# A change to a kernel

A Trainium2 kernel in raw Bass. Each change is traced through the code before it is run; then its result is given, and at the end why.

## The inputs

The reference program's inputs, by name, type and shape:

~~~text
x: float32 [100000, 64]
src: int32 [50000]
dst: int32 [50000]
edge_type_8: int32 [50000]
node_type_4: int32 [100000]
L0_gnn_k_lin: float32 [4, 64, 64]
L0_gnn_q_lin: float32 [4, 64, 64]
L0_gnn_v_lin: float32 [4, 64, 64]
L0_gnn_a_lin: float32 [4, 64, 64]
L0_gnn_rel_att: float32 [8, 64, 64]
L0_gnn_rel_msg: float32 [8, 64, 64]
L0_gnn_rel_pri: float32 [8]
L0_gnn_skip: float32 [4]
L1_gnn_proj_cosim: float32 [64, 64]
L1_gnn_W_ffn: float32 [64, 64]
L1_gnn_b_ffn: float32 [64]
L2_gnn_W0: float32 [64, 128]
L2_gnn_b0: float32 [128]
L2_gnn_W1: float32 [128, 64]
L2_gnn_b1: float32 [64]
L3_gnn_Wq: float32 [64, 64]
L3_gnn_bq: float32 [64]
L3_gnn_Wk: float32 [64, 64]
L3_gnn_bk: float32 [64]
L3_gnn_Wv: float32 [64, 64]
L3_gnn_bv: float32 [64]
L3_gnn_Wo: float32 [64, 64]
L3_gnn_bo: float32 [64]
L3_gnn_Wf: float32 [64, 64]
L3_gnn_bf: float32 [64]
L3_gnn_gamma: float32 [64]
L3_gnn_beta: float32 [64]
~~~

## The kernel

This version passes the check below. Parts that the changes do not touch are left out, as marked.

~~~python
from contextlib import ExitStack
import numpy as np
import concourse.bass as bass
from concourse import mybir
P = 128
D = 64
NODES = 100000
EDGES = 50000
GE = 512
TU = GE // P
U = 3
NG = -(-EDGES // (GE * U)) * U
EP = NG * GE
CH = EP // P
GN = 1024
RN = GN // P
NP = NG * GN
PADN = NODES
TW = 68
FAR = 8388608.0
# ... lines 21 to 27 stand in the diff
I32 = mybir.dt.int32
BF16 = mybir.dt.bfloat16
# ... lines 30 to 49 left out
class Step:
# ... lines 51 to 54 left out
    def on(self):
        return not isinstance(self.n, int) or 0 <= self.n < NG
    def first(self):
        return isinstance(self.n, int) and self.n == 0
# ... lines 59 to 61 left out
def wait(eng, sem, value, passed=None):
    if isinstance(value, int) and value <= 0:
        return
    eng.wait_ge(sem, value)
    if passed is not None and not isinstance(value, int):
        eng.sem_inc(passed, 1)
class Chain:
    def __init__(self, eng, sem, step, per):
        self.eng, self.sem, self.base, self.per, self.i = eng, sem, step.n * per, per, 0
    def link(self, ins):
        self.i += 1
        assert self.i <= self.per
        ins.then_inc(self.sem, 1)
        self.eng.wait_ge(self.sem, self.base + self.i)
    def put(self, ins):
        self.i += 1
        assert self.i <= self.per
        ins.then_inc(self.sem, 1)
# ... lines 80 to 85 left out
        self.rows = rows
        self.sum = sb(f"{name}_sum", [P, rows], F32)
        self.cent = sb(f"{name}_cent", [P, rows, D], F32)
        self.sq = sb(f"{name}_sq", [P, rows, D], F32)
        self.ss = sb(f"{name}_ss", [P, rows], F32)
        self.std = sb(f"{name}_std", [P, rows], F32)
        self.rstd = sb(f"{name}_rstd", [P, rows], F32)
        self.centered = sem(f"{name}_centered")
        self.squared = sem(f"{name}_squared")
# ... lines 95 to 97 left out
    def over(self, small):
        return small[:, :].unsqueeze(2).broadcast_to([P, self.rows, D])
# ... lines 100 to 130 left out
    def __init__(self, s, name, rows=RN):
        self.rows = rows
        self.sum, self.ss, self.std, self.rstd = [s.sb(f"{name}_{n}", [P, rows]) for n in ("sum", "ss", "std", "rstd")]
        self.sq = s.sb(f"{name}_sq", [P, rows, D])
        self.squared, self.summed, self.rooted, self.inverted = [
            s.sem(f"{name}_{n}") for n in ("squared", "summed", "rooted", "inverted")]
    def over(self, small):
        return small[:, :].unsqueeze(2).broadcast_to([P, self.rows, D])
# ... lines 139 to 152 left out
class Scope:
# ... lines 154 to 160 left out
    def sb(self, name, shape, dt=F32):
        return self.ctx.enter_context(self.nc.sbuf_tensor(f"{self.tag}_{name}", shape, dt))
    def ps(self, name, shape, dt=F32):
        return self.ctx.enter_context(self.nc.psum_tensor(f"{self.tag}_ps_{name}", shape, dt))
    def sem(self, name):
        self.used.append(self.nc.alloc_semaphore(f"{self.tag}_s_{name}"))
        return self.used[-1]
# ... lines 168 to 171 left out
def edge_rows(table, at, width=D):
# ... lines 173 to 179 left out
def build(nc, x, node_type, src_idx, dst_idx, etype_row, dst_row, chunk_id, edge_id, consts, weights, out):
# ... lines 181 to 189 left out
    e.SD = dram("sd", [EP, D])
    e.U2 = dram("u2", [EP + NP, D])
# ... lines 192 to 196 left out
    e.same_next = dram("same_next", [EP])
# ... lines 198 to 201 left out
    with ExitStack() as ctx:
        keep = Scope(nc, ctx, "keep")
        e.pe_passed, e.sp_passed, e.pool_passed = [keep.sem(f"{n}_passed") for n in ("pe", "sp", "pool")]
        e.cst = keep.sb("consts", [P, CONST_W])
        e.wts = keep.sb("weights", [P, WEIGHT_W])
# ... lines 207 to 213 stand in the diff
        e.a_pair = keep.sb("a_pair", [P, 2, D])
        e.msg_twice = keep.sb("msg_twice", [P, 4, 2, D])
        e.bias_h, e.bias_m = keep.sb("bias_h", [P, TU, 2, D], BF16), keep.sb("bias_m", [P, TU, 2, D], BF16)
        e.ones3 = keep.sb("ones3", [P, P], BF16)
        e.w1_pair = keep.sb("w1_pair", [P, 2, D])
# ... lines 219 to 224 left out
        e.gate = keep.sb("gate", [P, CH])
        e.idx1 = keep.sb("idx1", [P, CH], I32)
        e.idxsd = keep.sb("idxsd", [P, CH], I32)
        e.idx2 = keep.sb("idx2", [P, CH], I32)
# ... lines 229 to 239 left out
def tables(nc, e, dst_row, chunk_id, edge_id, src_idx, dst_idx, node_type, consts, weights):
    UT = 9
    NB = -(-CH // P)
    with ExitStack() as ctx:
# ... lines 244 to 251 left out
        rows = s.sb("rows", [P, P + 1])
# ... lines 253 to 266 left out
        loaded, chain, turned, carried, stored, back = [s.sem(n) for n in
# ... lines 268 to 272 left out
        with nc.Block() as block:
# ... lines 274 to 316 left out
            def _(v):
# ... lines 318 to 320 left out
                def link(ins):
                    n[0] += 1
                    ins.then_inc(chain, 1)
                    v.wait_ge(chain, n[0])
# ... lines 325 to 351 left out
                link(v.tensor_tensor(e.W["wob"], e.W["wob"], e.W["bf_64"], ALU.add))
                link(v.tensor_tensor(e.W["wob"][:, D:P], e.W["wob"][:, D:P], e.W["beta_64"], ALU.add))
# ... lines 354 to 368 left out
                def exact_thirds(to, half, bias):
                    link(v.tensor_copy(left[:, :], bias))
                    link(v.memset(total[:, :], 0.0))
                    for third in range(3):
                        link(v.tensor_copy(piece[:, :], left[:, :]))
                        link(v.tensor_copy(wide[:, :], piece[:, :]))
                        link(v.tensor_tensor(left[:, :], left[:, :], wide[:, :], ALU.subtract))
                        link(v.scalar_tensor_tensor(out=total[:, :], in0=wide[:, :], scalar=e.C["ident"][:, third:third + 1],
                                                    in1=total[:, :], op0=ALU.mult, op1=ALU.add))
# ... lines 378 to 384 stand in the diff
                    if st.on():
                        v.wait_ge(x_in[st.s], 16 * (st.k + 1))
                        wait(v, row_out[st.s], 16 * st.k)
                        v.tensor_copy(row[st.s][:, :, 0:D], xin[st.s][:, :, :]).then_inc(copied, 1)
                        v.tensor_copy(row[st.s][:, :, D], types[:, bass.ds(st.n * RN, RN)]).then_inc(typed, 1)
# ... lines 390 to 420 left out
        self.s, self.e, self.first, self.count = s, e, first, count
        slots = lambda name, n=U: [s.sb(f"d{name}_{i}", [P, RN, D]) for i in range(n)]
        one = lambda name: s.sb(f"d{name}", [P, RN, D])
        self.xin, self.x2, self.c2, self.h2, self.x3, self.h3, self.x4 = [
            slots(n) for n in ("x", "x2", "c2", "h2", "x3", "h3", "x4")]
        self.c3 = slots("c3", 2)
        self.hx, self.f1 = one("hx"), one("f1")
# ... lines 428 to 431 left out
        self.ps_m, self.ps_h = s.ps("dm", [P, RN, 2, D]), s.ps("dh", [P, RN, 2, D])
# ... lines 433 to 440 left out
        self.rows = lambda b: b.unsqueeze(1).broadcast_to([P, RN, D])
    def on(self, b):
        return 0 <= b.n < self.count
# ... lines 444 to 469 left out
        e, d, f, f1, g = self.e, st, st.back(2), st.back(3), st.back(4)
# ... lines 471 to 530 left out
        e, d, f, g, d1, f1 = self.e, st, st.back(2), st.back(4), st.back(1), st.back(3)
# ... lines 532 to 621 left out
def dense(nc, e, count):
    with ExitStack() as ctx:
# ... lines 624 to 626 left out
        XU = 6
        early = [b for b in range(NG) if b not in LATE]
        xd = [s.sb(f"xd{i}", [P, TU, TW]) for i in range(XU)]
        gathered, xd_out = s.sems("g", XU), s.sems("xdo", XU)
# ... lines 631 to 676 left out
def scores(nc, e):
    with ExitStack() as ctx:
# ... lines 679 to 685 left out
        ht = s.sb("ht", [P, 4, GE])
# ... lines 687 to 689 left out
        prod = s.sb("prod", [D, GE])
# ... lines 691 to 693 left out
        ps_t = s.ps("t", [P, 4, GE])
        ps_q, ps_kv, ps_r, ps_l = s.ps("q", [P, GE]), s.ps("kv", [P, GE]), s.ps("r", [D, GE]), s.ps("l", [P, TU])
        nrm = s.norm("n", R)
        gathered, et_in, h_out, xd_in, v_out = [s.sems(n) for n in ("g", "et", "ho", "xd", "vo")]
# ... lines 698 to 701 left out
        h_done, hx_done, turned, ht_kept, q_ready, kv_ready = [
            s.sem(n) for n in ("h", "hx", "tu", "hk", "q", "kv")]
        q_used, r_ready, kv_kept, prod_done, l_ready, l_kept = [s.sem(n) for n in ("qu", "rr", "kvk", "pd", "lr", "lk")]
        ptr_c = s.sem("ptr")
        with nc.Block() as block:
# ... lines 707 to 841 left out
            def _(pe):
# ... lines 843 to 880 left out
                wait(pe, l_kept, NG)
                wait(pe, type_kept, NG)
                for b in range(NB):
                    n = min(P, CH - b * P)
                    pe.transpose(ps_t[0:n, b, 0:P], lmajor[:, b * P:b * P + n], e.C["ident"])
                    m = pe.transpose(ps_t[0:n, b, P:2 * P], tmajor[:, b * P:b * P + n], e.C["ident"])
                m.then_inc(l_turned, 1)
def softmax(nc, e):
# ... lines 889 to 894 stand in the diff
        carried = s.sb("carried", [1, P + 1])
# ... lines 896 to 898 left out
        ps_a, ps_b, ps_c = s.ps("a", [1, P]), s.ps("b", [1, P]), s.ps("c", [P, 1])
        loaded, stored, chain, p_ready, iot = s.sem("loaded"), s.sem("stored"), s.sem("chain"), s.sem("pr"), s.sem("iot")
        local, turned, row_done, back, alpha_done = [s.sem(n) for n in ("local", "turned", "row", "back", "alpha")]
        max_done = s.sem("maxd")
        with nc.Block() as block:
# ... lines 904 to 909 stand in the diff
            @block.gpsimd
# ... lines 911 to 913 left out
            def _(a):
                a.wait_ge(max_done, 1)
                a.activation(m[:, :], lg[:, :], ACT.Exp).then_inc(p_ready, 1)
# ... lines 917 to 929 left out
            def _(v):
                n = [0]
                def link(ins):
                    n[0] += 1
                    ins.then_inc(chain, 1)
                    v.wait_ge(chain, n[0])
                def seg_scan(i, val, pre, x, is_max):
                    rev = slice(None, None, -1 if i % 2 else 1)
                    same = e.segn if i % 2 else e.segc
# ... lines 939 to 961 left out
                    else:
                        link(v.scalar_tensor_tensor(out=val[:, :], in0=pre[:, :], scalar=carry[:, 0:1], in1=val[:, :],
# ... lines 964 to 969 stand in the diff
                v.tensor_tensor(lg[:, :], lg[:, :], a1[:, :], ALU.subtract).then_inc(max_done, 1)
                v.wait_ge(p_ready, 1)
# ... lines 972 to 993 left out
def attend(nc, e):
    with ExitStack() as ctx:
        s = Scope(nc, ctx, "at")
        slots = lambda name, shape, dt=F32: [s.sb(f"{name}{i}", shape, dt) for i in range(U)]
        vin, al, same, dty = [slots(n, [P, GE]) for n in ("v", "al", "same", "dty")]
# ... lines 999 to 1008 left out
        ps_t = s.ps("t", [P, GE])
        nrm = s.norm("n", TU)
        v_in, et_in, al_in, same_in, dty_in, xd_in, h_out, xh_out = [
            s.sems(n) for n in ("v", "et", "al", "sa", "dt", "xd", "ho", "xho")]
        vx_done, m_ready, am_done, agg_done, aggx_done, y_ready, x1_kept, h_done, turned, kept = [
            s.sem(n) for n in ("vx", "mr", "am", "ag", "agx", "yr", "x1", "h", "tu", "kept")]
        with nc.Block() as block:
# ... lines 1016 to 1118 left out
            def _(pe):
                def body(st):
# ... lines 1121 to 1127 left out
                    if f.on():
                        ps = ps_y[f.n % 2]
# ... lines 1130 to 1138 left out
                    if d.on():
                        wait(pe, vx_done, d.n + 1, e.pe_passed)
                        wait(pe, am_done, d.n - (U - 1), e.pe_passed)
                        for r in range(4):
                            m = pe.matmul(ps_m[d.s][:, :], e.msg_twice[:, r, :, :].rearrange("p a f -> p (a f)"), vx[d.s][:, r, :],
# ... lines 1144 to 1185 stand in the diff
        with nc.Block() as block:
            @block.gpsimd
            def _(pool):
                def body(st):
                    wait(pool, turned, st.n - (U - 1), e.pool_passed)
                    wait(pool, sq1, st.n - (U - 1), e.pool_passed)
# ... lines 1192 to 1194 left out
            def _(sp):
                def body(st):
# ... lines 1197 to 1202 left out
                    if b.on():
                        wait(sp, b_kept, b.n + 1, e.sp_passed)
                        sp.dma_start(edge_rows(e.SD, pos(b) * GE), sdr[b.s][:, :, :]).then_inc(sd_out[b.s], 16)
                run_groups(sp, body, U, 4)
                for i in range(U):
                    wait(sp, sd_out[i], 16 * (NG // U), e.sp_passed)
            @block.vector
            def _(v):
                v.memset(nacc[D:P, :, :], 0.0).then_inc(cleared, 1)
                def body(st):
# ... lines 1213 to 1243 stand in the diff
                    n[0] += 1
                    ins.then_inc(fin, 1)
                    v.wait_ge(fin, n[0])
                v.wait_ge(sq1, NG)
                v.wait_ge(sq2, NG)
# ... lines 1249 to 1253 left out
                v.wait_ge(c_kept, NG)
                link(v.tensor_scalar(e.gate[:, :], e.gate[:, :], scale[:, 0:1], -5.0, ALU.mult, ALU.max))
                v.tensor_scalar(e.gate[:, :], e.gate[:, :], 5.0, None, ALU.min).then_inc(clip_done, 1)
                v.wait_ge(gate_done, 1)
                v.tensor_tensor(e.gate[:, :], e.gate[:, :], e.has[:, :], ALU.mult)
            @block.scalar
# ... lines 1260 to 1268 stand in the diff
                        a.activation(junk_s[:, :, :], hs[st.s][:, :, :], ACT.Square,
                                     accum_out=nacc[:, 0, bass.ds(st.n, 1)]).then_inc(sq1, 1)
                    if b.on():
                        a.wait_ge(b_ready, b.n + 1)
                        wait(a, sd_out[b.s], 16 * b.k)
                        a.copy(sdr[b.s][:, :, :], ps_b[:, :, :]).then_inc(b_kept, 1)
                    if st.on():
                        a.wait_ge(hb_done, st.n + 1)
                        wait(a, sq2, st.n)
# ... lines 1278 to 1285 stand in the diff
                a.activation(nsq[:, :], ps_n[:, :], ACT.Sqrt).then_inc(rooted, 1)
                a.wait_ge(clip_done, 1)
                a.activation(e.gate[:, :], e.gate[:, :], ACT.Exp).then_inc(gate_done, 1)
            @block.tensor
            def _(pe):
                def body(st):
# ... lines 1292 to 1299 stand in the diff
                            m = pe.transpose(ps_b[:, u, :], sd[b.s][:, u * P:(u + 1) * P], e.C["ident"][0:D, 0:D])
                        m.then_inc(b_ready, 1)
# ... lines 1302 to 1326 stand in the diff
        x1 = [s.sb(f"x1{i}", [D, GE]) for i in range(U)]
        agg = [s.sb(f"agg{i}", [D, GE]) for i in range(U)]
# ... lines 1329 to 1331 left out
        ps_t, ps_x = [s.ps(f"t{i}", [D, GE]) for i in range(U)], [s.ps(f"x{i}", [P, TU, D]) for i in range(U)]
        ps_f = s.ps("f", [D, GE])
        nrm = s.norm("n", TU)
        gathered, same_in, x1_in, x2_out, h2_out = [s.sems(n) for n in ("g", "sa", "x1", "x2", "h2")]
        gm_done, turned, agg_done, f_ready, relu_done, x2_done, x_ready, h_done = [
            s.sem(n) for n in ("gm", "tu", "ag", "fr", "rd", "xd", "xr", "hd")]
        with nc.Block() as block:
            @block.gpsimd
# ... lines 1340 to 1346 stand in the diff
                def body(st):
                    b = st.back(1)
                    if b.on():
                        wait(sp, agg_done, b.n - (U - 1), e.sp_passed)
                        sp.dma_start(same[b.s][:, :], over_parts(e.same_prev, b.n * GE, D)).then_inc(same_in[b.s], 16)
                    b = st.back(3)
                    if b.on():
                        wait(sp, x2_done, b.n - (U - 1), e.sp_passed)
                        sp.dma_start(x1[b.s][:, :], e.XH1[D:P, bass.ds(b.n * GE, GE)]).then_inc(x1_in[b.s], 16)
# ... lines 1356 to 1421 left out
            def _(pe):
                def body(st):
# ... lines 1424 to 1435 left out
                    if x.on():
                        wait(pe, x2_done, x.n + 1, e.pe_passed)
                        wait(pe, nrm.centered, x.n - (U - 1), e.pe_passed)
                        for u in range(TU):
                            m = pe.transpose(ps_x[x.s][:, u, :], x2[x.s][:, u * P:(u + 1) * P], e.C["ident"][0:D, 0:D])
                        m.then_inc(x_ready, 1)
                run_groups(pe, body, U, 5)
# ... lines 1443 to 1450 stand in the diff
        x2 = [s.sb(f"x2{i}", [D, GE]) for i in range(U)]
# ... lines 1452 to 1457 left out
        ps_t = [s.ps(f"t{i}", [D, GE]) for i in range(U)]
        ps_o, ps_1, ps_2, ps_x, ps_h = (s.ps("o", [D, GE]), s.ps("h1", [P, GE]), s.ps("h2", [D, GE]),
                                        s.ps("x", [P, TU, D]), s.ps("h", [P, GE]))
        last = s.sb("last", [P, CH])
        nrm = s.norm("n", TU)
        gathered, own_in, same_in, x2_in, h_out, xh_out = [s.sems(n) for n in ("g", "own", "sa", "x2", "ho", "xo")]
        t_ready, o_ready, agg_done, hh_done, h1_ready, hid_done, h2_ready, x3_done = [
            s.sem(n) for n in ("tr", "or", "ag", "hh", "h1", "hid", "h2", "x3")]
        x_ready, x_kept, h_done, hx_turned, kept, last_done = [s.sem(n) for n in ("xr", "xk", "hd", "ht", "kp", "ld")]
        with nc.Block() as block:
            @block.gpsimd
# ... lines 1469 to 1475 stand in the diff
                def body(st):
                    if st.on():
                        i, at = st.s, st.n * GE
                        wait(sp, o_ready, st.n - (U - 1), e.sp_passed)
                        sp.dma_start(own[i][:, :, :], edge_rows(e.U2, at)).then_inc(own_in[i], 16)
                        wait(sp, agg_done, st.n - (U - 1), e.sp_passed)
                        sp.dma_start(same[i][:, :], over_parts(e.same_prev, at, D)).then_inc(same_in[i], 16)
# ... lines 1483 to 1594 left out
def heads(nc, e):
    with ExitStack() as ctx:
        s = Scope(nc, ctx, "hd")
        gat = [s.sb(f"gat{i}", [P, TU, D]) for i in range(U)]
        xl = [s.sb(f"xl{i}", [P, GE]) for i in range(U)]
# ... lines 1600 to 1625 stand in the diff
            @block.gpsimd
            def _(pool):
                def body(st):
                    if st.on():
                        wait(pool, turned, st.n - (U - 1), e.pool_passed)
# ... lines 1631 to 1644 left out
            def _(sp):
                def body(st):
                    if st.on():
# ... lines 1648 to 1651 left out
                        sp.dma_start(same[i][:, :], over_parts(e.same_next, at, P)).then_inc(same_in[i], 16)
                run_groups(sp, body, U, 0)
            @block.vector
            def _(v):
                for i in range(U):
                    v.memset(wn[i][D:P, :], 1.0).then_inc(ones_in, 1)
                def body(st):
                    b, c, g = st.back(1), st.back(2), st.back(4)
# ... lines 1660 to 1687 stand in the diff
                        nrm.sumsq(v, g)
# ... lines 1689 to 1720 stand in the diff
            def _(a):
                a.preload_act_table_set("natural_log_exp_and_others")
                def body(st):
                    b, c, g = st.back(1), st.back(2), st.back(4)
# ... lines 1725 to 1735 stand in the diff
                    if g.on():
                        a.wait_ge(nrm.summed, g.n + 1)
                        a.activation(nrm.std[:, :], nrm.ss[:, :], ACT.Ln, bias=e.C["eps"], scale=1.0 / D).then_inc(lnc, 1)
# ... lines 1739 to 1760 stand in the diff
                wait(pe, ones_in, U)
                def body(st):
                    b, f = st.back(1), st.back(3)
# ... lines 1764 to 1796 stand in the diff
    put = lambda name, a: c.__setitem__((slice(0, a.shape[0]), slice(*CONST_AT[name])), a)
    put("ident", np.eye(P, dtype=np.float32))
    put("ones", np.ones((P, P), np.float32))
# ... lines 1800 to 1808 left out
    def put(name, a, row=0, col=0):
        a = np.asarray(a)
        at = WEIGHT_AT[name][0] + col
        w[row:row + a.shape[0], at:at + a.shape[1]] = a
# ... lines 1813 to 1816 left out
    for half in range(2):
# ... lines 1818 to 1830 left out
    for half in range(2):
        put("w0", i["L2_gnn_W0"], half * D)
        for copy in range(2):
# ... lines 1834 to 1844 left out
    for half in range(2):
# ... lines 1846 to 1883 left out
~~~

## The check

Each version is built for the chip and then run in the instruction-level simulator with its race detector on. The run must end, and the outputs must be finite and agree with the reference within bounds. A version can fail by a data race, a semaphore race, a deadlock, NaN or inf, wrong values, a read of memory that it has not written, or a refusal by the build. The simulator fills memory that was never written with NaN and refuses most reads of bytes that still belong to an earlier tile. The race detector takes semaphore waits and drains, with what follows from them, as order. Queue order serves between TensorE's matmuls and transposes, except in the row-tile case below; on another engine it does not order a compute instruction's write after an earlier compute instruction's read, whatever the distance. It also counts as data races, when nothing orders them, two engines on one PSUM bank and 32-partition quadrant, reads included; two matmuls from different row tiles of one tiling mode into one bank and quadrant; and two Pool instructions in which different Q7 cores both read or both write the same 16 partitions, the cores being counted from each operand's start partition. A wait on an engine's compute instruction covers its earlier compute instructions. Most reads of SBUF or PSUM bytes last written under another tensor's name are refused, padding included.

## Change 1, to the kernel above

~~~diff
--- before.py
+++ after.py
@@ -21,7 +21,6 @@
 BIG = 1.7e38
 EPS = 1e-5
 LAST = 2
-REST = 128
 EARLY = 56
 LATE = [b for b in range(NG) if b * (NG - EARLY) // NG != (b + 1) * (NG - EARLY) // NG]
 F32 = mybir.dt.float32
@@ -207,7 +206,9 @@
         e.C = {n: e.cst[:, a:b] for n, (a, b) in CONST_AT.items()}
         e.W = {n: e.wts[:, a:b] for n, (a, b) in WEIGHT_AT.items()}
         e.relu_b = keep.sb("relu_b", [P, D])
-        e.bq8 = keep.sb("bq8", [P, 1])
+        e.bq8, e.bk_up = keep.sb("bq8", [P, 1]), keep.sb("bk_up", [P, 1])
+        e.wq_twice, e.w_vk = keep.sb("wq_twice", [P, P]), keep.sb("w_vk", [P, P])
+        e.ident_bf, e.next_rows = keep.sb("ident_bf", [P, P], BF16), keep.sb("next_rows", [P, GE], BF16)
         e.bfo = keep.sb("bfo", [P, D])
         e.bfo_cent = keep.sb("bfo_cent", [P, D])
         e.bfo_beta = keep.sb("bfo_beta", [P, D])
@@ -378,7 +379,13 @@
                     link(v.tensor_copy(to[:, :, half, :], total[:, :].unsqueeze(1).broadcast_to([P, TU, D])))
                 thirds = {16: (e.bias_h, 0, e.bfo_cent[:, :]), 32: (e.bias_h, 1, e.bfo_beta[:, :]),
                           48: (e.bias_m, 0, e.W["b1_row"]), 64: (e.bias_m, 1, b1_cent[:, :])}
-                link(v.tensor_scalar(e.bq8[:, :], e.W["bq"], 1.0 / 8.0, None, ALU.mult))
+                for half in range(2):
+                    up = slice(half * D, (half + 1) * D)
+                    link(v.tensor_scalar(e.bq8[up, :], e.W["bq"][0:D, :], 1.0 / 8.0, None, ALU.mult))
+                    link(v.tensor_copy(e.bk_up[up, :], e.W["bk"][0:D, :]))
+                    link(v.tensor_copy(e.wq_twice[0:D, up], e.W["wq"][0:D, :]))
+                    link(v.tensor_copy(e.w_vk[0:D, up], e.W["wk" if half else "wv"][0:D, :]))
+                link(v.tensor_copy(e.ident_bf[:, :], e.C["ident"]))
                 v.wait_ge(cleared, UT)
                 v.wait_ge(types_in, 16)
                 def body(st):
@@ -889,6 +896,8 @@
     with ExitStack() as ctx:
         s = Scope(nc, ctx, "sm")
         lg, a1, a2, a3, a4, m = [s.sb(n, [P, CH]) for n in ("lg", "a1", "a2", "a3", "a4", "m")]
+        next_f = s.sb("next_f", [NG, GE])
+        rows_in = s.sem("rows_in")
         ones = s.sb("ones", [P, CH])
         ends = s.sb("ends", [1, 2, P])
         srcs = s.sb("srcs", [P, NG, TU])
@@ -904,6 +913,7 @@
             @block.sync
             def _(sp):
                 sp.dma_start(lg[:, :], e.logit.rearrange("(p j) -> p j", j=CH)).then_inc(loaded, 16)
+                sp.dma_start(next_f[:, :], e.same_next.rearrange("(g x) -> g x", x=GE)).then_inc(rows_in, 16)
                 wait(sp, alpha_done, 1, e.sp_passed)
                 sp.dma_start(e.alpha.rearrange("(p j) -> p j", j=CH), a1[:, :]).then_inc(stored, 16)
                 wait(sp, stored, 16, e.sp_passed)
@@ -964,6 +974,8 @@
                                                     op0=ALU.mult, op1=ALU.add))
                 link(v.memset(ones[:, :], 1.0))
                 v.wait_ge(loaded, 16)
+                v.wait_ge(rows_in, 16)
+                link(v.tensor_copy(e.next_rows[0:NG, :], next_f[:, :]))
                 seg_scan(0, a1, a2, lg, True)
                 seg_scan(1, a3, a4, lg, True)
                 link(v.tensor_tensor(a1[:, :], a1[:, :], a3[:, :], ALU.max))
@@ -1144,42 +1156,35 @@
                                           start=(r == 0), stop=(r == 3))
                         m.then_inc(m_ready, 1)
                 run_groups(pe, body, U, 5)
-def gather(pool, table, idx_all, gat, gathered, st, pos, rows, rest=None, rested=None):
+def gather(pool, table, idx_all, gat, gathered, st, pos, rows):
     i = st.s
     for u in range(TU):
         c = pos * TU + u
         pool.indirect_dma_start(gat[i][:, u, :], None, table,
                                 bass.IndirectOffsetOnAxis(ap=idx_all[:, c:c + 1], axis=0),
                                 bounds_check=rows - 1, oob_is_err=False).then_inc(gathered[i], 16)
-        if rest is not None:
-            wait(pool, rested, st.n * TU + u)
-            pool.memset(rest[:, :], 0.0).then_inc(rested, 1)
 def difference(nc, e):
     with ExitStack() as ctx:
         s = Scope(nc, ctx, "df")
         hs = [s.sb(f"hs{i}", [P, TU, D]) for i in range(U)]
         hd = [s.sb(f"hd{i}", [D, GE]) for i in range(U)]
         same = [s.sb(f"same{i}", [D, GE]) for i in range(U)]
-        lastv = s.sb("lastv", [D, GE])
         hb = [s.sb(f"hb{i}", [D, GE]) for i in range(U)]
         prod = [s.sb(f"prod{i}", [D, GE]) for i in range(U)]
-        diff = s.sb("diff", [D, GE])
         sd = [s.sb(f"sd{i}", [D, GE]) for i in range(U)]
-        act = s.sb("act", [D, GE])
-        junk_s, junk_d = s.sb("junk_s", [P, TU, D]), s.sb("junk_d", [D, GE])
+        junk_s, junk_d, junk_p = s.sb("junk_s", [P, TU, D]), s.sb("junk_d", [D, GE]), s.sb("junk_p", [P, TU, D])
         sdr = [s.sb(f"sdr{i}", [P, TU, D]) for i in range(U)]
         nacc = s.sb("nacc", [P, 2, NG])
         ntot = s.sb("ntot", [P, 2])
         nsq = s.sb("nsq", [P, 2])
         scale = s.sb("scale", [P, 1])
         ps_t = [s.ps(f"t{i}", [D, GE]) for i in range(U)]
-        ps_p, ps_c, ps_b = s.ps("p", [D, GE]), s.ps("c", [P, TU]), s.ps("b", [P, TU, D])
+        ps_p, ps_l, ps_b = s.ps("p", [P, TU, D]), s.ps("l", [D, GE]), s.ps("b", [P, TU, D])
         ps_n = s.ps("n", [P, 2])
         gathered, hd_in, same_in, sd_out = [s.sems(n) for n in ("g", "hd", "sa", "so")]
         turned, last_done, hb_done, prod_done, diff_done, sd_done = [
             s.sem(n) for n in ("tu", "ld", "hb", "pd", "dd", "sdd")]
-        p_ready, relu_done, c_ready, c_kept, b_ready, b_kept, sq1, sq2 = [
-            s.sem(n) for n in ("pr", "rd", "cr", "ck", "br", "bk", "sq1", "sq2")]
+        p_ready, c_kept, b_ready, b_kept, sq1, sq2 = [s.sem(n) for n in ("pr", "ck", "br", "bk", "sq1", "sq2")]
         cleared, fin, tot_done, n_ready, gate_done, rooted, clip_done = [
             s.sem(n) for n in ("clr", "fin", "td", "nr", "gd", "rt", "cl")]
         pos = lambda st: st.n * -1 + (NG - 1)
@@ -1213,31 +1218,32 @@
                     b = st.back(1)
                     if b.on():
                         v.wait_ge(turned, b.n + 1)
-                        wait(v, b_ready, b.n - (U - 1))
-                        v.tensor_tensor(diff[:, :], ps_t[b.s][:, :], hb[b.s][:, :], ALU.subtract).then_inc(diff_done, 1)
+                        v.wait_ge(hb_done, b.n + 1)
+                        wait(v, p_ready, b.n - (U - 1))
+                        v.tensor_tensor(prod[b.s][:, :], ps_t[b.s][:, :], hb[b.s][:, :], ALU.mult).then_inc(prod_done, 1)
                     if st.on():
                         i = st.s
                         v.wait_ge(hd_in[i], 16 * (st.k + 1))
                         v.wait_ge(same_in[i], 16 * (st.k + 1))
-                        v.scalar_tensor_tensor(out=lastv[:, :], in0=same[i][:, :], scalar=-1.0, in1=hd[i][:, :],
+                        wait(v, hb_done, st.n)
+                        v.scalar_tensor_tensor(out=ps_l[:, :], in0=same[i][:, :], scalar=-1.0, in1=hd[i][:, :],
                                                op0=ALU.add, op1=ALU.mult).then_inc(last_done, 1)
                     if b.on():
+                        v.wait_ge(prod_done, b.n + 1)
+                        v.tensor_tensor(ps_t[b.s][:, :], ps_t[b.s][:, :], hb[b.s][:, :], ALU.subtract).then_inc(diff_done, 1)
+                    if st.on():
+                        v.wait_ge(last_done, st.n + 1)
+                        wait(v, sq2, st.n - (U - 1))
+                        v.tensor_tensor_scan(hb[i][:, ::-1], same[i][:, ::-1], ps_l[:, ::-1],
+                                             0.0 if st.first() else hb[(i - 1) % U][:, 0:1],
+                                             ALU.mult, ALU.subtract).then_inc(hb_done, 1)
+                    if b.on():
                         v.wait_ge(diff_done, b.n + 1)
-                        v.tensor_tensor_scan(sd[b.s][:, ::-1], same[b.s][:, ::-1], diff[:, ::-1],
+                        wait(v, sd_done, b.n)
+                        wait(v, b_ready, b.n - (U - 1))
+                        v.tensor_tensor_scan(sd[b.s][:, ::-1], same[b.s][:, ::-1], ps_t[b.s][:, ::-1],
                                              0.0 if b.first() else sd[(b.s - 1) % U][:, 0:1],
                                              ALU.mult, ALU.add).then_inc(sd_done, 1)
-                    if st.on():
-                        v.wait_ge(last_done, st.n + 1)
-                        wait(v, sq2, st.n - (U - 1))
-                        v.tensor_tensor_scan(hb[i][:, ::-1], same[i][:, ::-1], lastv[:, ::-1],
-                                             0.0 if st.first() else hb[(i - 1) % U][:, 0:1],
-                                             ALU.mult, ALU.subtract).then_inc(hb_done, 1)
-                    if b.on():
-                        v.tensor_tensor(prod[b.s][:, :], ps_t[b.s][:, :], hb[b.s][:, :], ALU.mult).then_inc(prod_done, 1)
-                    if st.on():
-                        v.wait_ge(hb_done, st.n + 1)
-                    if b.on():
-                        v.wait_ge(sd_done, b.n + 1)
                 run_groups(v, body, U, 1)
                 n = [0]
                 def link(ins):
@@ -1260,9 +1266,6 @@
             def _(a):
                 def body(st):
                     b = st.back(2)
-                    if b.on():
-                        a.wait_ge(p_ready, b.n + 1)
-                        a.activation(act[:, :], ps_p[:, :], ACT.Relu).then_inc(relu_done, 1)
                     if st.on():
                         a.wait_ge(gathered[st.s], 16 * TU * (st.k + 1))
                         wait(a, sq1, st.n)
@@ -1278,8 +1281,12 @@
                         a.activation(junk_d[:, :], hb[st.s][:, :], ACT.Square,
                                      accum_out=nacc[0:D, 1, bass.ds(st.n, 1)]).then_inc(sq2, 1)
                     if b.on():
-                        a.wait_ge(c_ready, b.n + 1)
-                        a.copy(e.gate[:, bass.ds(pos(b) * TU, TU)], ps_c[:, :]).then_inc(c_kept, 1)
+                        a.wait_ge(p_ready, b.n + 1)
+                        wait(a, c_kept, b.n)
+                        for u in range(TU):
+                            c = pos(b) * TU + u
+                            m = a.activation(junk_p[:, u, :], ps_p[:, u, :], ACT.Relu, accum_out=e.gate[:, c:c + 1])
+                        m.then_inc(c_kept, 1)
                 a.wait_ge(cleared, 1)
                 run_groups(a, body)
                 a.wait_ge(n_ready, 1)
@@ -1292,8 +1299,11 @@
                     b = st.back(2)
                     if b.on():
                         wait(pe, prod_done, b.n + 1, e.pe_passed)
-                        wait(pe, relu_done, b.n, e.pe_passed)
-                        pe.matmul(ps_p[:, :], e.W["proj"][0:D, :], prod[b.s][:, :], start=True, stop=True).then_inc(p_ready, 1)
+                        wait(pe, c_kept, b.n, e.pe_passed)
+                        for u in range(TU):
+                            m = pe.matmul(ps_p[:, u, :], prod[b.s][:, u * P:(u + 1) * P], e.W["proj"][0:D, :],
+                                          start=(u == 0), stop=(u == TU - 1), skip_group_check=True)
+                        m.then_inc(p_ready, 1)
                         wait(pe, sd_done, b.n + 1, e.pe_passed)
                         wait(pe, b_kept, b.n, e.pe_passed)
                         for u in range(TU):
@@ -1302,25 +1312,16 @@
                     if st.on():
                         i = st.s
                         wait(pe, gathered[i], 16 * TU * (st.k + 1), e.pe_passed)
-                        wait(pe, prod_done, st.n - (U - 1), e.pe_passed)
+                        wait(pe, sd_done, st.n - (U - 1), e.pe_passed)
                         for u in range(TU):
                             m = pe.transpose(ps_t[i][:, u * P:(u + 1) * P], hs[i][:, u, :], e.C["ident"])
                         m.then_inc(turned, 1)
-                    if b.on():
-                        wait(pe, relu_done, b.n + 1, e.pe_passed)
-                        wait(pe, c_kept, b.n, e.pe_passed)
-                        for u in range(TU):
-                            m = pe.matmul(ps_c[:, u:u + 1], act[:, u * P:(u + 1) * P], e.C["ones"][0:D, 0:1],
-                                          start=(u == 0), stop=(u == TU - 1), skip_group_check=True)
-                        m.then_inc(c_ready, 1)
                 run_groups(pe, body)
                 wait(pe, tot_done, 1, e.pe_passed)
                 pe.matmul(ps_n[:, :], e.C["ones"], ntot[:, :], start=True, stop=True).then_inc(n_ready, 1)
 def propagate(nc, e):
     with ExitStack() as ctx:
         s = Scope(nc, ctx, "pr")
-        rest = s.sb("rest", [P, REST])
-        rested = s.sem("rested")
         gat = [s.sb(f"gat{i}", [P, TU, D]) for i in range(U)]
         gm = [s.sb(f"gm{i}", [P, TU, D]) for i in range(U)]
         same = [s.sb(f"same{i}", [D, GE]) for i in range(U)]
@@ -1340,7 +1341,7 @@
             def _(pool):
                 def body(st):
                     wait(pool, gm_done, st.n - (U - 1), e.pool_passed)
-                    gather(pool, e.SD, e.idxsd, gat, gathered, st, st.n, EP, rest, rested)
+                    gather(pool, e.SD, e.idxsd, gat, gathered, st, st.n, EP)
                 run_groups(pool, body, U, 0)
             @block.sync
             def _(sp):
@@ -1443,8 +1444,6 @@
 def mlp(nc, e):
     with ExitStack() as ctx:
         s = Scope(nc, ctx, "ml")
-        rest = s.sb("rest", [P, REST])
-        rested = s.sem("rested")
         gat = [s.sb(f"gat{i}", [P, TU, D]) for i in range(U)]
         own = [s.sb(f"own{i}", [P, TU, D]) for i in range(U)]
         same = [s.sb(f"same{i}", [D, GE]) for i in range(U)]
@@ -1469,7 +1468,7 @@
             def _(pool):
                 def body(st):
                     wait(pool, t_ready, st.n - (U - 1), e.pool_passed)
-                    gather(pool, e.U2, e.idx2, gat, gathered, st, st.n, EP + NP, rest, rested)
+                    gather(pool, e.U2, e.idx2, gat, gathered, st, st.n, EP + NP)
                 run_groups(pool, body, U, 0)
             @block.sync
             def _(sp):
@@ -1600,26 +1599,24 @@
         same = [s.sb(f"same{i}", [P, GE]) for i in range(U)]
         xb = [s.sb(f"xb{i}", [P, GE]) for i in range(U)]
         ht = s.sb("ht", [D, GE])
-        qt = [s.sb(f"qt{i}", [D, GE]) for i in range(U)]
+        qt = [s.sb(f"qt{i}", [P, GE]) for i in range(U)]
         vt = [s.sb(f"vt{i}", [D, GE]) for i in range(U)]
         prod = s.sb("prod", [D, GE])
         clip = s.sb("clip", [P, GE])
-        wz = [s.sb(f"wz{i}", [P, GE]) for i in range(U)]
         wv = [s.sb(f"wv{i}", [P, GE]) for i in range(U)]
         lnz = s.sb("lnz", [P, GE])
-        rz = s.sb("rz", [P, GE])
         tz = s.sb("tz", [P, GE])
-        rn = s.sb("rn", [D, GE])
         wn = [s.sb(f"wn{i}", [P, GE]) for i in range(U)]
         f1 = s.sb("f1", [P, TU, D])
         x4 = [s.sb(f"x4{i}", [P, TU, D]) for i in range(U)]
-        ps_t, ps_q, ps_k, ps_v, ps_s = s.ps("t", [D, GE]), s.ps("q", [D, GE]), s.ps("k", [D, GE]), s.ps("v", [D, GE]), s.ps("s", [P, GE])
-        ps_h = [s.ps(f"h{i}", [P, TU, 2 * D]) for i in range(U)]
+        ps_t, ps_vk, ps_r, ps_same = [s.ps(n, [P, GE]) for n in ("t", "vk", "r", "same")]
+        ps_s = [s.ps(f"s{i}", [P, GE]) for i in range(2)]
+        ps_h = [s.ps(f"h{i}", [P, TU, 2 * D]) for i in range(2)]
         nrm = s.norm("n", TU)
         gathered, xl_in, same_in, x4_out = [s.sems(n) for n in ("g", "xl", "sa", "xo")]
-        (turned, ht_kept, xb_done, k_ready, q_ready, v_ready, q_kept, v_kept, prod_done, s_ready, clip_done,
+        (turned, ht_kept, same_ready, xb_done, vk_ready, q_ready, q_kept, v_kept, prod_done, s_ready, clip_done,
          w_done, wz_done, wv_done, lnz_done, rz_done, tz_done, rn_done, wn_done, h_ready, x4_done, lnc, ones_in) = [
-            s.sem(n) for n in ("tu", "htk", "xb", "kr", "qr", "vr", "qk", "vk", "pd", "sr", "cl", "wd",
+            s.sem(n) for n in ("tu", "htk", "smr", "xb", "vkr", "qr", "qk", "vk", "pd", "sr", "cl", "wd",
                                "wzd", "wvd", "lz", "rz", "tz", "rn", "wn", "hr", "x4", "ln", "on")]
         pos = lambda st: st.n * -1 + (NG - 1)
         with nc.Block() as block:
@@ -1660,28 +1657,30 @@
                     ch = Chain(v, nrm.chain, g, 3)
                     if c.on():
                         i = c.s
+                        sw = ps_s[c.n % 2]
                         v.wait_ge(w_done, c.n + 1)
                         v.wait_ge(v_kept, c.n + 1)
-                        v.tensor_tensor(wz[i][0:D, :], vt[i][:, :], wz[i][0:D, :], ALU.mult).then_inc(wz_done, 1)
-                    if b.on():
-                        v.wait_ge(k_ready, b.n + 1)
+                        v.tensor_tensor(sw[0:D, :], vt[i][:, :], sw[0:D, :], ALU.mult).then_inc(wz_done, 1)
+                    if b.on():
+                        v.wait_ge(vk_ready, b.n + 1)
                         v.wait_ge(q_kept, b.n + 1)
                         wait(v, s_ready, b.n)
-                        v.scalar_tensor_tensor(out=prod[:, :], in0=ps_k[:, :], scalar=e.W["bk"][0:D, :], in1=qt[b.s][:, :],
+                        v.scalar_tensor_tensor(out=prod[:, :], in0=ps_vk[D:P, :], scalar=e.bk_up[D:P, :], in1=qt[b.s][D:P, :],
                                                op0=ALU.add, op1=ALU.mult).then_inc(prod_done, 1)
                     if c.on():
                         v.wait_ge(wz_done, c.n + 1)
+                        v.wait_ge(same_in[i], 16 * (c.k + 1))
                         wait(v, wn_done, c.n - (U - 1))
-                        v.tensor_tensor_scan(wv[i][:, ::-1], same[i][:, ::-1], wz[i][:, ::-1],
+                        v.tensor_tensor_scan(wv[i][:, ::-1], same[i][:, ::-1], sw[:, ::-1],
                                              0.0 if c.first() else wv[(i - 1) % U][:, 0:1],
                                              ALU.mult, ALU.add).then_inc(wv_done, 1)
                     if st.on():
                         j = st.s
                         v.wait_ge(xl_in[j], 16 * (st.k + 1))
-                        v.wait_ge(same_in[j], 16 * (st.k + 1))
+                        v.wait_ge(same_ready, st.n + 1)
                         wait(v, h_ready, st.n - (U - 1))
                         wait(v, xb_done, st.n)
-                        v.tensor_tensor_scan(xb[j][:, ::-1], same[j][:, ::-1], xl[j][:, ::-1],
+                        v.tensor_tensor_scan(xb[j][:, ::-1], ps_same[:, ::-1], xl[j][:, ::-1],
                                              0.0 if st.first() else xb[(j - 1) % U][:, 0:1],
                                              ALU.mult, ALU.add).then_inc(xb_done, 1)
                     if g.on():
@@ -1689,32 +1688,34 @@
                     if b.on():
                         v.wait_ge(s_ready, b.n + 1)
                         wait(v, w_done, b.n)
-                        v.tensor_scalar(clip[:, :], ps_s[:, :], 5.0, -5.0, ALU.min, ALU.max).then_inc(clip_done, 1)
-                    if g.on():
+                        v.tensor_scalar(clip[:, :], ps_s[b.n % 2][:, :], 5.0, -5.0, ALU.min, ALU.max).then_inc(clip_done, 1)
+                    if g.on():
+                        hg = ps_h[g.n % 2]
                         nrm.recip(v, ch, g)
-                        ch.put(v.tensor_tensor(f1[:, :, :], ps_h[g.s][:, :, 0:D], nrm.over(nrm.rstd), ALU.mult))
+                        ch.put(v.tensor_tensor(hg[:, :, 0:D], hg[:, :, 0:D], nrm.over(nrm.rstd), ALU.mult))
                     if c.on():
                         v.wait_ge(rz_done, c.n + 1)
                         wait(v, rn_done, c.n)
-                        v.scalar_tensor_tensor(out=tz[D:P, :], in0=wv[i][D:P, :], scalar=1.0, in1=rz[D:P, :],
+                        v.scalar_tensor_tensor(out=tz[D:P, :], in0=wv[i][D:P, :], scalar=1.0, in1=ps_r[D:P, :],
                                                op0=ALU.add, op1=ALU.mult).then_inc(tz_done, 1)
                     if g.on():
                         ch.join()
-                        ch.put(v.tensor_tensor(f1[:, :, :], f1[:, :, :],
+                        ch.put(v.tensor_tensor(f1[:, :, :], hg[:, :, 0:D],
                                                e.W["gamma"].unsqueeze(1).broadcast_to([P, TU, D]), ALU.mult))
                     if c.on():
                         v.wait_ge(tz_done, c.n + 1)
-                        v.scalar_tensor_tensor(out=rn[:, :], in0=tz[D:P, :], scalar=-2.0, in1=rz[D:P, :],
+                        wait(v, wn_done, c.n)
+                        v.scalar_tensor_tensor(out=ps_r[0:D, :], in0=tz[D:P, :], scalar=-2.0, in1=ps_r[D:P, :],
                                                op0=ALU.add, op1=ALU.mult).then_inc(rn_done, 1)
                     if g.on():
                         ch.join()
                         wait(v, x4_out[g.s], 16 * TU * g.k)
-                        v.tensor_tensor(x4[g.s][:, :, :], f1[:, :, :], ps_h[g.s][:, :, D:2 * D], ALU.add).then_inc(x4_done, 1)
+                        v.tensor_tensor(x4[g.s][:, :, :], f1[:, :, :], hg[:, :, D:2 * D], ALU.add).then_inc(x4_done, 1)
                         ch.end()
                     if c.on():
                         v.wait_ge(rn_done, c.n + 1)
                         wait(v, h_ready, c.n - (U - 1))
-                        v.scalar_tensor_tensor(out=wn[i][0:D, :], in0=wv[i][0:D, :], scalar=-1.0, in1=rn[:, :],
+                        v.scalar_tensor_tensor(out=wn[i][0:D, :], in0=wv[i][0:D, :], scalar=-1.0, in1=ps_r[0:D, :],
                                                op0=ALU.mult, op1=ALU.mult).then_inc(wn_done, 1)
                 run_groups(v, body, U, 4)
             @block.scalar
@@ -1725,11 +1726,11 @@
                     if g.on():
                         a.wait_ge(h_ready, g.n + 1)
                         wait(a, nrm.summed, g.n)
-                        a.activation(nrm.sq[:, :, :], ps_h[g.s][:, :, 0:D], ACT.Square).then_inc(nrm.squared, 1)
+                        a.activation(nrm.sq[:, :, :], ps_h[g.n % 2][:, :, 0:D], ACT.Square).then_inc(nrm.squared, 1)
                     if st.on():
                         a.wait_ge(turned, st.n + 1)
-                        wait(a, v_ready, st.n)
-                        a.copy(ht[:, :], ps_t[:, :]).then_inc(ht_kept, 1)
+                        wait(a, vk_ready, st.n)
+                        a.copy(ht[:, :], ps_t[0:D, :]).then_inc(ht_kept, 1)
                     if c.on():
                         a.wait_ge(wv_done, c.n + 1)
                         a.activation(lnz[D:P, :], wv[c.s][D:P, :], ACT.Ln, bias=e.C["ones"][D:P, 0:1]).then_inc(lnz_done, 1)
@@ -1739,22 +1740,21 @@
                     if c.on():
                         a.wait_ge(lnz_done, c.n + 1)
                         wait(a, rn_done, c.n)
-                        a.activation(rz[D:P, :], lnz[D:P, :], ACT.Exp, scale=-1.0).then_inc(rz_done, 1)
+                        a.activation(ps_r[D:P, :], lnz[D:P, :], ACT.Exp, scale=-1.0).then_inc(rz_done, 1)
                     if g.on():
                         a.wait_ge(lnc, g.n + 1)
                         a.activation(nrm.std[:, :], nrm.std[:, :], ACT.Exp, scale=0.5).then_inc(nrm.rooted, 1)
                     if st.on():
                         a.wait_ge(q_ready, st.n + 1)
                         wait(a, prod_done, st.n - (U - 1))
-                        a.activation(qt[st.s][:, :], ps_q[:, :], ACT.Identity, bias=e.bq8[0:D, :], scale=1.0 / 8.0).then_inc(q_kept, 1)
+                        a.activation(qt[st.s][D:P, :], ps_t[D:P, :], ACT.Identity, bias=e.bq8[D:P, :], scale=1.0 / 8.0).then_inc(q_kept, 1)
                     if b.on():
                         a.wait_ge(clip_done, b.n + 1)
-                        wait(a, wv_done, b.n - (U - 1))
-                        a.activation(wz[b.s][:, :], clip[:, :], ACT.Exp).then_inc(w_done, 1)
-                    if st.on():
-                        a.wait_ge(v_ready, st.n + 1)
+                        a.activation(ps_s[b.n % 2][:, :], clip[:, :], ACT.Exp).then_inc(w_done, 1)
+                    if st.on():
+                        a.wait_ge(vk_ready, st.n + 1)
                         wait(a, wz_done, st.n - (U - 1))
-                        a.activation(vt[st.s][:, :], ps_v[:, :], ACT.Identity, bias=e.W["bv"][0:D, :]).then_inc(v_kept, 1)
+                        a.activation(vt[st.s][:, :], ps_vk[0:D, :], ACT.Identity, bias=e.W["bv"][0:D, :]).then_inc(v_kept, 1)
                 run_groups(a, body, U, 4)
             @block.tensor
             def _(pe):
@@ -1764,33 +1764,35 @@
                     if f.on():
                         i = f.s
                         wait(pe, wn_done, f.n + 1, e.pe_passed)
-                        wait(pe, x4_done, f.n - (U - 1), e.pe_passed)
+                        wait(pe, x4_done, f.n - 1, e.pe_passed)
                         for u in range(TU):
-                            pe.matmul(ps_h[i][:, u, :], xb[i][:, u * P:(u + 1) * P], e.W["wfx"], start=(u == 0),
+                            pe.matmul(ps_h[f.n % 2][:, u, :], xb[i][:, u * P:(u + 1) * P], e.W["wfx"], start=(u == 0),
                                       stop=False, skip_group_check=True)
-                            m = pe.matmul(ps_h[i][:, u, :], wn[i][:, u * P:(u + 1) * P], e.W["wob"], start=False,
+                            m = pe.matmul(ps_h[f.n % 2][:, u, :], wn[i][:, u * P:(u + 1) * P], e.W["wob"], start=False,
                                           stop=(u == TU - 1), skip_group_check=True)
                         m.then_inc(h_ready, 1)
                     if st.on():
-                        i = st.s
+                        i, c = st.s, pos(st)
+                        wait(pe, xb_done, st.n, e.pe_passed)
+                        pe.matmul(ps_same[:, :], e.ident_bf[0:NG, c:c + 1].broadcast_to([NG, P]), e.next_rows[0:NG, :],
+                                  start=True, stop=True).then_inc(same_ready, 1)
                         wait(pe, gathered[i], 16 * TU * (st.k + 1), e.pe_passed)
                         wait(pe, ht_kept, st.n, e.pe_passed)
+                        wait(pe, q_kept, st.n, e.pe_passed)
                         for u in range(TU):
-                            m = pe.transpose(ps_t[:, u * P:(u + 1) * P], gat[i][:, u, :], e.C["ident"])
+                            m = pe.transpose(ps_t[0:D, u * P:(u + 1) * P], gat[i][:, u, :], e.C["ident"])
                         m.then_inc(turned, 1)
                     if b.on():
                         wait(pe, prod_done, b.n + 1, e.pe_passed)
-                        wait(pe, clip_done, b.n, e.pe_passed)
-                        pe.matmul(ps_s[:, :], e.C["heads"][0:D, :], prod[:, :], start=True, stop=True).then_inc(s_ready, 1)
+                        wait(pe, wv_done, b.n - 1, e.pe_passed)
+                        pe.matmul(ps_s[b.n % 2][:, :], e.C["heads"][0:D, :], prod[:, :], start=True, stop=True).then_inc(s_ready, 1)
                     if st.on():
                         wait(pe, xb_done, st.n + 1, e.pe_passed)
-                        wait(pe, q_kept, st.n, e.pe_passed)
-                        pe.matmul(ps_q[:, :], e.W["wq"][0:D, :], xb[i][0:D, :], start=True, stop=True).then_inc(q_ready, 1)
                         wait(pe, ht_kept, st.n + 1, e.pe_passed)
+                        pe.matmul(ps_t[:, :], e.wq_twice[0:D, :], xb[i][0:D, :], start=True, stop=True).then_inc(q_ready, 1)
                         wait(pe, prod_done, st.n, e.pe_passed)
-                        pe.matmul(ps_k[:, :], e.W["wk"][0:D, :], ht[:, :], start=True, stop=True).then_inc(k_ready, 1)
                         wait(pe, v_kept, st.n, e.pe_passed)
-                        pe.matmul(ps_v[:, :], e.W["wv"][0:D, :], ht[:, :], start=True, stop=True).then_inc(v_ready, 1)
+                        pe.matmul(ps_vk[:, :], e.w_vk[0:D, :], ht[:, :], start=True, stop=True).then_inc(vk_ready, 1)
                 run_groups(pe, body, U, 3)
 def constants():
     c = np.zeros((P, CONST_W), np.float32)
~~~

### Trace

**1. Hunks in order.**
- `REST` goes.
- keep gains `bk_up`, `wq_twice`, `w_vk`, `ident_bf`, `next_rows`.
- tables fills all of these except `next_rows`, `ident_bf` whole and the others in two halves.
- softmax loads `same_next` into `next_f` (semaphore `rows_in`) and casts it to `next_rows`.
- `gather` loses the Pool memset and `rested`; propagate and mlp follow.
- difference: `lastv` becomes `ps_l`, `diff` is written in place in `ps_t`, `ps_p` becomes [P,TU,D], `ps_c` and `act` go, and ACT sums into `gate`. The Vector order changes.
- heads: q goes into `ps_t`, v and k share `ps_vk`, `rz`/`rn` live in `ps_r`, `wz` becomes `ps_s[2]`, `ps_h` drops to 2 banks, and `ps_same` comes from a matmul.

**2. Constants.** NG = 33·3 = 99, EP = 50688, CH = 396. For half 0 and 1, `up` is 0:64 and 64:128. `w_vk` columns 0:64 hold wv and 64:128 hold wk; both old matmuls gave D rows, so the widths are 64. Every op is linked. Rows 0:D of `wq_twice` and `w_vk` are written, and only `[0:D, :]` is read. `bq8` is now filled from `bq` rows 0:D in both halves. Does a reader want the old upper rows? The printed reader was `e.bq8[0:D, :]`; the use in scores, if any, is left out. keep grows by about 2.3 KB; the total cannot be formed.

**3. softmax.** `next_f` is [99,512] from 50688 elements, exact. `v.wait_ge(rows_in, 16)` precedes the cast, and the cast is linked. Rows 0:99 of `next_rows` are written. Who writes `same_next`? The line is left out; nothing printed in softmax writes it.

**4. gather.** `rested` was incremented and waited only on Pool, over its private `rest`. No printed DMA depended on that memset. Nothing is left waiting on `rested`.

**5. difference banks.** `ps_t` 3, p, l, b and n make 7. Each matmul output stays within one bank.

**6. Vector, trip n=5 (b=4, slots 2 and 1).** `prod[1]` waits turned 5, hb_done 5 and p_ready 2, so PE has finished batch 1's `prod[1]`. `ps_l` is written after hb_done 5, the count that covers scan 4's read. The in-place `ps_t[1]` subtract waits prod_done 5. Scan hb 5 writes `hb[2]`, last used for batch 2. Its readers were the prod and subtract of trip 3, both waited there, scan 3 as initial value (hb_done), and ACT's Square (sq2 ≥ 3 covers batch 2). Scan sd 4 waits diff_done 5, sd_done 4 and b_ready 2. The sd output slot and its initial value are therefore ordered. Trip 0 uses 0.0 for the initial value, and b is off.

Does PE refill `ps_t` too early? The transpose at n=5 writes slot 2 after sd_done ≥ 3, so batch 2's last reader has finished. The move from prod_done to sd_done matches the new order.

Does the SP reload of `same` name a semaphore whose meaning moved? prod_done now fires before the sd scan reads `same`. That wait line is left out. If it names sd_done it still covers both scans.

**7. Gate.** `out[edge,d] = sum_k prod[k,edge]·proj[k,d]` is the old product transposed; the Relu sum over d goes to column pos·4+u, as before. start is set only at u=0, which clears the bank's bits. The Trainium skill's page "PSUM — Partial Sum Buffer" says a later matmul without the flag overwrites where bits are clear, so u=1..3 land on disjoint columns correctly. PE waits `c_kept` b.n before rewriting `ps_p`. ACT's `junk_p` rewrite waits c_kept b.n, whose last activation covers the four. Vector waits c_kept 99 before using gate.

**8. Deadlock in difference.** PE trip n needs prod and sd of n-2, made in Vector trip n-1, which needs turned n-2 from PE trip n-2 and p_ready for batch n-5. ACT trip n needs p_ready for n-2 from PE trip n. In the loops every edge between PE, Vector and ACT points backwards or within PE → ACT or Vector → ACT (`hb_done`).

**9. heads banks.** t, vk, r, same = 4, s = 2, h = 2: 8 banks of 2048 bytes, exactly full (`ps_h` is 4·128·4 = 2048).

Is `ps_s[c.n % 2]` indexable? A register n would fail on a Python list. `run_groups` is left out; attend's `ps_y[f.n % 2]` runs inside such a body, which suggests plain integers but does not prove it.

**10. `ps_t`.** Transposes fill rows 0:64, ACT copies to `ht`, PE waits ht_kept n+1, then q fills all 128 rows. ACT reads D:P with `bq8[D:P]`. The next transposes wait q_kept n. Slot `qt[st.s]` waits prod_done n-2.

**11. `ps_vk`.** ACT reads rows 0:64 and Vector 64:128; these are different quadrants, which the same page treats as free of collision. PE rewrites after prod_done n and v_kept n. In prod, `bk_up` and `qt` both start at 64.

**12. `ps_s`, n=5.** PE writes s(4) to bank 0 after wv_done ≥ 3, so scan 2, the last reader of bank 0, is done. clip waits s_ready, Exp waits clip_done, the vt multiply waits w_done, the scan waits wz_done. Vector's work on c=3 is in bank 1. All 128 rows are written by the heads matmul and by Exp.

**13. `ps_r`.** ACT writes D:P after rn_done c.n, so both earlier reads are done. Meanwhile Vector's wn may read 0:D, in other quadrants. rn's write to 0:D waits wn_done c.n. Each Vector op has one PSUM tensor input.

**14. `ps_h`, n=5.** f=2 writes bank 0 after x4_done ≥ 1, so batch 0's add is done. g=1 uses bank 1. The in-place multiply follows ACT's Square, through squared and the sum. Then f1 after `ch.join()`. Is f1 safe against the previous x4 read? The chained recip wait lies between and covers earlier Vector work. The chain printed here still has two puts.

**15. `ps_same`.** The stationary operand is `ident_bf[0:99, c]` repeated 128 times: out[m,x] = next_rows[c,x], exact for 0/1 in bf16. Both operands are bf16. The column may start 2 bytes off a word, legal by element alignment. PE waits xb_done n before overwriting, and the scan waits same_ready n+1. The SBUF `same` is now read only by the wv scan, under its own same_in wait.

**16. Cycle in heads, trip n.** PE: wn(n-3), then x4 up to n-5, both from Vector trip n-1; same matmul; transposes; then prod(n-1), which Vector reaches before the xb scan; s; then xb(n). Vector needs w and v_kept of n-2 (ACT trip n-2 or n-1) and q_kept of n-1, then same_ready n, already issued ahead of s. clip needs s_ready, before PE's xb wait. ACT's rz needs Vector's wv of n-2 and, through `rn_done`, rn of n-3. No cycle. In the tail, st is off and each wait goes with its own block.

**17. Weighing.** No printed line fails. Riskiest is the reused `ps_s` bank, closed by `wait(pe, wv_done, b.n - 1, e.pe_passed)`. What remains are the unseen SP wait in difference, any reader of `bq8` in scores, and the modulo index. The forecast is a pass.

Verdict before the run: it passes the check (chance of passing: 80 in 100).

### Result

The version passed the check. It also gave the right result on a Trainium2 chip.

## Why change 1 passed

A near version failed with a data race:

~~~text
RaceCondition: Single-core race (core 0)
READ(hd_same2) without proper synchronization with prior op WRITE(hd_same2) that updates hd_s_sa2 to 528, but this READ only waited on hd_s_sa2 >= 512 since its last clear or decrement (2915 increments before that are not counted). The prior op is SDMA packets on HWDGE queue of SP (qSPDynamicHW) engines 0,1,2,3,4,5,6,7,8,9,10,11,12,13,14,15 (#2746 on engine 0).
[cut]
~~~

From that version to this one:

~~~diff
--- before.py
+++ after.py
@@ -1670,4 +1670,5 @@
                     if c.on():
                         v.wait_ge(wz_done, c.n + 1)
+                        v.wait_ge(same_in[i], 16 * (c.k + 1))
                         wait(v, wn_done, c.n - (U - 1))
                         v.tensor_tensor_scan(wv[i][:, ::-1], same[i][:, ::-1], sw[:, ::-1],
~~~

The place that could most easily break is the `wv` scan in heads. It reads `same[i][:, ::-1]`, which SP fills by DMA. In the earlier kernel the `xb` scan read `same` first, and its `v.wait_ge(same_in[j], 16 * (st.k + 1))` stood two trips before the `wv` scan of that batch on the same engine. This change lets the `xb` scan read `ps_same` under `same_ready`, so that wait goes. `same_ready` comes from a matmul over `e.next_rows` and says nothing about the DMA into `same`.

The line that keeps it right is `v.wait_ge(same_in[i], 16 * (c.k + 1))` before the scan.

The near version differs by that line alone. Its message names a READ of `hd_same2` against a load that raises `hd_s_sa2` to 528, with only 512 known. 528 is 16·33, so k = 32 in slot 2, batch 3·32 + 2 = 98, the last of 99. The message does not name the READ, but the `wv` scan is the only printed line of heads that reads `same`, and the wait added before it is the whole repair. Where the knowledge of 512 came from is not printed.

The deciding rule comes from the DMA page and the message: only the full increment shows that the data landed. The near version on a chip: not run.

The trace in hindsight. The forecast was right. Step 15 decided it, with "read only by the wv scan, under its own same_in wait", though it did not say that the older wait in the `xb` block had gone, and step 17 ranked `ps_s` as riskiest instead. Steps 2, 6 and 9 rested on left-out lines: readers of `bq8` in scores, SP's reload of `same` in difference, and the index in `ps_s[c.n % 2]`. The pass settles that the modulo builds, and that the check finds no fault in the other two. Step 3 left the writer of `same_next` unseen; the pass settles that it is written before the load.

To carry over. When a scan stops reading a DMA-filled buffer and its semaphore wait goes with it, check that each remaining reader of that buffer is still ordered after the full DMA count, by its own wait or by another one that leads to it.
